# A change to a kernel

A Trainium2 kernel in raw Bass. Each change is traced through the code before it is run; then its result is given, and at the end why.

## The inputs

From the reference program:

~~~python
kernel_name = 'mk_adaln_d2_jaxref_r8_429ca6'
~~~

The reference program's inputs, by name, type and shape:

~~~text
L0_attn_x: float32 [32, 256, 128]
L0_attn_w_q: float32 [128, 128]
L0_attn_w_k: float32 [128, 128]
L0_attn_w_v: float32 [128, 128]
L0_attn_g_q: float32 [8]
L0_attn_g_k: float32 [8]
L0_attn_w_o: float32 [128, 128]
L0_attn_b_o: float32 [128]
L0_attn_gamma: float32 [128]
L0_attn_beta: float32 [128]
L0_ffn_controller: float32 [128, 32, 4]
L0_ffn_f1: float32 [128, 32, 4, 32]
L0_ffn_bias: float32 [32, 4, 32]
L0_ffn_f2: float32 [32, 4, 32, 128]
L0_c: float32 [32, 128]
L0_wmod: float32 [128, 768]
L1_attn_Wq: float32 [128, 128]
L1_attn_bq: float32 [128]
L1_attn_Wk: float32 [128, 128]
L1_attn_bk: float32 [128]
L1_attn_Wv: float32 [128, 128]
L1_attn_bv: float32 [128]
L1_attn_Wo: float32 [128, 128]
L1_attn_bo: float32 [128]
L1_ffn_w1_w: float32 [512, 128]
L1_ffn_w1_s: float32 [512]
L1_ffn_w2_w: float32 [512, 128]
L1_ffn_w2_s: float32 [512]
L1_ffn_h1_w: float32 [512, 512]
L1_ffn_h1_s: float32 [512]
L1_ffn_h2_w: float32 [512, 512]
L1_ffn_h2_s: float32 [512]
L1_ffn_w3_w: float32 [128, 512]
L1_ffn_w3_s: float32 [128]
L1_c: float32 [32, 128]
L1_wmod: float32 [128, 768]
~~~

## The kernel

This version passes the check below. Parts that the changes do not touch are left out, as marked.

~~~python
from contextlib import ExitStack
import numpy as np
import concourse.bass as bass
from concourse import mybir
F32 = mybir.dt.float32
F32R = mybir.dt.float32r
F16 = mybir.dt.float16
BF16 = mybir.dt.bfloat16
I32 = mybir.dt.int32
ALU = mybir.AluOpType
ACT = mybir.ActivationFunctionType
AX = mybir.AxisListType
P = 128
B = 32
# ... lines 15 to 36 left out
    for i in range(3):
        left = row - parts.sum(axis=0, dtype=np.float32)
        parts[i] = (left.view(np.uint32) & np.uint32(0xFFFF0000)).view(np.float32)
    return parts
def wait(eng, sem, n):
# ... lines 42 to 47 stand in the diff
    with eng.Fori(0, pair_count) as i:
        step(i * 2 + pair_first, pair_first % 2)
        step(i * 2 + (pair_first + 1), (pair_first + 1) % 2)
    for b in range(pair_first + 2 * pair_count, last + 1):
        step(b, b % 2)
def setup_phase(nc, ctx, dram, sbuf, psum):
# ... lines 54 to 75 left out
    with nc.Block() as block:
        @block.sync
        def _(sp):
# ... lines 79 to 83 left out
            for dst, src in dram["loads"]:
                sp.dma_start(dst, src).then_inc(weights_loaded, 16)
# ... lines 86 to 90 left out
        def _(act):
# ... lines 92 to 94 left out
        def _(pe):
# ... lines 96 to 106 left out
        def _(pool):
# ... lines 108 to 110 left out
        def _(dve):
# ... lines 112 to 147 left out
def attention_0(nc, ctx, dram, sbuf, psum):
# ... lines 149 to 153 left out
    def sb(name, shape, dt=F32):
        return ctx.enter_context(nc.sbuf_tensor("a0_" + name, shape, dt))
    X, ident, ident16 = sbuf["X"], sbuf["ident"], sbuf["ident16"]
# ... lines 157 to 180 left out
    SC = [psum[:, 1024 * i:1024 * (i + 1)] for i in range(2)]
    PO = psum[:, 2048:2048 + UNIT]
    PT, PQ = psum[:, 2560:3072], psum[:, 3072:3584]
# ... lines 184 to 201 left out
    def tiles(b):
        return X[:, bass.ds(b * TT, TT), :] if not isinstance(b, int) else X[:, b * TT:(b + 1) * TT, :]
    def tile(b, t):
        return X[:, bass.ds(b * TT + t, 1), :] if not isinstance(b, int) else X[:, b * TT + t:b * TT + t + 1, :]
    def rows_of(b, row, n):
        src = dram["table"]
        src = src[bass.ds(b, 1), row:row + n, :] if not isinstance(b, int) else src[b:b + 1, row:row + n, :]
        return src.rearrange("o r d -> (o r d)").partition_broadcast(P)
    def x_rows(b):
        src = dram["x"]
        return src[:, bass.ds(b * TT, TT), :] if not isinstance(b, int) else src[:, b * TT:(b + 1) * TT, :]
    def there(b):
        return not isinstance(b, int) or 0 <= b < B
    def up_to(n):
        return min(n, B) if isinstance(n, int) else n
    def every(eng, step):
        stepped(eng, -3, B + 1, 4, 12, step)
    with nc.Block() as block:
        @block.sync
        def _(sp):
# ... lines 222 to 241 left out
            for dst, src in dram["experts_loads"]:
                sp.dma_start(dst, src).then_inc(dram["experts_loaded"], 16)
            stepped(sp, 0, B - 1, 4, 12, step)
        @block.tensor
        def _(pe):
# ... lines 247 to 271 left out
            def turn_keys(n, p):
# ... lines 273 to 275 left out
                for t in range(TT):
                    for g in range(G):
                        last = nc.tensor.transpose(PT16[:, g * T + t * P:g * T + (t + 1) * P],
                                                   stack[p][:, 1, t * H + G * g:t * H + G * (g + 1), :, :].rearrange("p h s d -> p (h s d)"),
                                                   ident16[:, :])
                last.then_inc(kstack_psum, 1)
            def turn_queries(n, p):
                pe.wait_ge(kT_done, n + 1)
                for t in range(TT):
                    for g in range(G):
                        last = nc.tensor.transpose(PT16[:, g * T + t * P:g * T + (t + 1) * P],
                                                   stack[p][:, 0, t * H + G * g:t * H + G * (g + 1), :, :].rearrange("p h s d -> p (h s d)"),
                                                   ident16[:, :])
# ... lines 289 to 296 left out
            def scores(b, p, c):
# ... lines 298 to 302 left out
                for kb in range(TT):
                    for r in range(2):
                        rows = slice(32 * (r0 + r), 32 * (r0 + r) + 32)
                        last = nc.tensor.matmul(SC[c % 2][:, (TT * r + kb) * T:(TT * r + kb + 1) * T],
# ... lines 307 to 319 left out
            def project_out(n, p):
                pe.wait_ge(oT_done, n + 1)
                pe.wait_ge(wo_done, n + 1)
                pe.wait_ge(gT_done, up_to(n + 2))
                wait(pe, x_done, n)
# ... lines 325 to 330 stand in the diff
                        scores(b, p, 2 * pair)
                        scores(b, p, 2 * pair + 1)
                    if pair == 0:
                        if there(b - 1):
                            heads(b - 1, 1 - p, G - 1)
# ... lines 336 to 339 left out
                    elif there(b):
                        heads(b, p, pair - 1)
                    if pair == 1 and there(b + 1):
                        turn_keys(b + 1, 1 - p)
                    if pair == 2:
                        if there(b + 1):
                            turn_queries(b + 1, 1 - p)
                        if there(b):
                            turn_gates(b, p)
                    if pair == 3:
                        if there(b - 1):
# ... lines 351 to 356 stand in the diff
        def _(act):
            def square(n):
                act.wait_ge(qk_psum, n + 1)
                wait(act, norm2_done, n)
                nc.scalar.activation(squares[:, :, :].rearrange("p a d -> p (a d)"), PQ, ACT.Square).then_inc(squares_done, 1)
            def gate(n, p):
# ... lines 363 to 372 left out
                nc.scalar.activation(gate_q[p][:, :, :].rearrange("p t (v d) -> p (t v) d", d=HD),
                                     gate_tanh[:, 0, :, :].rearrange("p t v -> p (t v)").unsqueeze(2).broadcast_to([P, TT * H, HD]),
# ... lines 375 to 379 left out
            def prob(b, c):
                act.wait_ge(scores_ready, b * CHUNKS + (c + 1))
                wait(act, heads_done, b * G + (c // 2 - 1))
                nc.scalar.activation(probs[:, c % 4, :, :, 0:T].rearrange("p r k q -> p (r k) q"),
                                     SC[c % 2].rearrange("p (a q) -> p a q", q=T), ACT.Tanh,
# ... lines 385 to 397 left out
        def _(pool):
# ... lines 399 to 405 left out
            def modulate(n, p):
# ... lines 407 to 409 left out
                nc.gpsimd.tensor_tensor(scaled[:, :, :], xhat[:, :, :],
                                        mod_norm[p][:, 0:1, :].broadcast_to([P, TT, D]), ALU.mult).then_inc(scaled_done, 1)
                pool.wait_ge(scaled_done, n + 1)
                wait(pool, turned, n)
                nc.gpsimd.tensor_tensor(h[:, :, :], scaled[:, :, :],
                                        mod_norm[p][:, 1:2, :].broadcast_to([P, TT, D]), ALU.add).then_inc(h_done, 1)
# ... lines 416 to 419 left out
            def gate_out(n, p):
# ... lines 421 to 424 left out
                nc.gpsimd.tensor_tensor(tiles(n), tiles(n), mod_gate[p][:, 1:2, :].broadcast_to([P, TT, D]),
# ... lines 426 to 436 left out
        def _(dve):
# ... lines 438 to 448 left out
            def standardise(n, src, dst, mom, rstd, rstd_done, done):
                dve.wait_ge(rstd_done, n + 1)
                for t in range(TT):
                    last = nc.vector.tensor_scalar(dst[:, t, :], src(t), mom[:, t, 0:1], rstd[:, t:t + 1], ALU.subtract, ALU.mult)
# ... lines 453 to 511 left out
            def scale(n):
                dve.wait_ge(newton, n * RSQRT_STEPS + RSQRT_STEPS)
                wait(dve, stacks_done, n)
                nc.vector.tensor_tensor(qkn[:, :, :, :].rearrange("p k t (h d) -> p t k h d", d=HD),
                                        PQ.rearrange("p (t k h d) -> p t k h d", t=TT, k=2, d=HD),
                                        rnorm[:, :].rearrange("p (t k h) -> p t k h", t=TT, k=2).unsqueeze(4).broadcast_to([P, TT, 2, H, HD]),
# ... lines 518 to 546 left out
            def values(n, p):
# ... lines 548 to 550 left out
                nc.vector.tensor_tensor(vdiag[p], PV.rearrange("p (a r d) -> p a r d", r=G, d=HD),
                                        gate_k[:, :].rearrange("p (a r) -> p a r", r=G).unsqueeze(3).broadcast_to([P, TT * G, G, HD]),
# ... lines 553 to 628 left out
    with nc.Block() as block:
        @block.gpsimd
        def _(pool):
# ... lines 632 to 635 left out
CB_ = 8
NCHUNK = B // CB_
CG = CB_ * T // GT
# ... lines 639 to 642 left out
def score_bound(nc, ctx, dram, sbuf, psum):
    def sem(name):
        return dram["semaphores"].enter_context(nc.semaphore("s1_" + name))
    def sb(name, shape, dt=F32):
        return ctx.enter_context(nc.sbuf_tensor("s1_" + name, shape, dt))
# ... lines 648 to 686 left out
def experts_0(nc, ctx, dram, sbuf, psum):
    def sem(name):
        return dram["semaphores"].enter_context(nc.semaphore("e_" + name))
    def sb(name, shape, dt=F32):
        return ctx.enter_context(nc.sbuf_tensor("e_" + name, shape, dt))
    X, ident, minus_half, eps = (sbuf[k] for k in ("X", "ident", "minus_half", "eps"))
    ctrl, f1, f2, bias, tie, first_row = sbuf["experts"]
    mod_norm = [sb(f"mod_norm{i}", [P, 2, D]) for i in range(HB)]
    gates = sb("gates", [P, CB_, D])
# ... lines 696 to 701 left out
    takenT = sb("takenT", [P, 2 * CB_, T])
# ... lines 703 to 711 left out
    bank = [psum[:, 512 * i:512 * (i + 1)] for i in range(8)]
    B_HT, B_TAKEN = bank[0][:, 0:T], bank[0][:, T:2 * T]
    B_SCORE, B_OUT = bank[1][:, 0:T], bank[1][:, T:2 * T]
    B_TURN, B_SLOTS = bank[2:4], bank[4:8]
# ... lines 716 to 721 left out
    sent_psum, sent_done, inner_psum, inner_done, relued_done = map(
# ... lines 723 to 725 left out
    turned_back, givenT_dve, givenT_act, out_psum, delta_done, x_done = map(
        sem, ("turned_back", "givenT_dve", "givenT_act", "out_psum", "delta", "x_done"))
    bound_squares, bound_sums, bound_vector, bound_done = score_bound(nc, ctx, dram, sbuf, psum)
    TB_ = CB_ * TT
    LAG = CB_ + 1
    STEPS = B + LAG + 1
    QUARTERS = range(4, 8)
    def front(n):
        return 0 <= n < B
    def back(i):
        u = i - LAG
        return divmod(u, CB_) if 0 <= u < B else (None, None)
    def handed_before_score(i):
        u = min(max(i - LAG, 0), B)
        return CB_ * (u // CB_) + 2 * max(0, u % CB_ - 4)
    HALVED = [i for i in range(STEPS) if front(i - 1) and back(i)[1] in (2, 3)]
    def second_banks(m, r, half):
        if m == NCHUNK - 1 and r % 2:
            return [bank[4], bank[5]] if half else [bank[0], bank[1]]
        return [bank[6], bank[7]] if half else [bank[2], bank[3]]
# ... lines 746 to 749 left out
    with nc.Block() as block:
        @block.sync
        def _(sp):
# ... lines 753 to 756 left out
            def load_gates(m):
                wait(sp, delta_done, m * CB_)
                for j in range(CB_):
                    sp.dma_start(gates[:, j, :], rows_of(m * CB_ + j, ROW_GB0, 1)).then_inc(gates_loaded, 16)
# ... lines 761 to 763 left out
            for n in range(HB, B):
                if n % CB_ == 0 and n >= 3 * CB_:
                    load_gates(n // CB_ - 2)
# ... lines 767 to 770 left out
        def _(pe):
            def turn(i):
                wait(pe, turned_done, i)
                if front(i):
# ... lines 775 to 777 left out
                if front(i - 1):
                    wait(pe, takenT_done, i)
                    for t in range(TT):
                        last = nc.tensor.transpose(B_TAKEN[:, t * P:(t + 1) * P], takenT[:, (i - 1) % (2 * CB_), t * P:(t + 1) * P],
                                                   ident[:, :])
                last.then_inc(turned, 1)
            def score(i):
# ... lines 785 to 790 stand in the diff
            def send(i):
                wait(pe, turned_done, i + 1)
                wait(pe, sent_done, i - 1)
                wait(pe, given_act, max(0, (i - LAG - 4) // CB_ + 1) * ROUNDS)
                n = i - 1
# ... lines 796 to 801 left out
            def send_half(i, half):
                wait(pe, turned_done, i + 1)
                wait(pe, sent_done, i - 1)
                if half == 1:
                    wait(pe, half_psum, HALVED.index(i) + 1)
# ... lines 807 to 814 left out
            def first_matrices(m, r):
                wait(pe, sent_done, (m + 1) * CB_)
# ... lines 817 to 827 left out
            def second_matrices(i, m, r):
# ... lines 829 to 832 left out
                for half in range(2):
                    if alone and r == 1 and half == 0:
                        wait(pe, turned_done, B + 1)
                        wait(pe, takenT_done, B)
                        wait(pe, delta_done, m * CB_)
                    if alone and r == 1 and half == 1:
                        wait(pe, sent_done, B)
                    if r == 0 and half == 0:
                        wait(pe, inner_done, (m + 1) * ROUNDS)
                    if r == 0 and half == 1:
                        wait(pe, sent_done, min(i - 1, B))
# ... lines 844 to 859 left out
            def hand_back(m, j, choices):
                wait(pe, takenT_done, choices)
                wait(pe, delta_done, m * CB_ + j)
                for t in range(TT):
                    q = j * TT + t
                    wait(pe, (givenT_dve, givenT_act)[q % 2], m * (TB_ // 2) + (q // 2 + 1))
                    for g in range(TG):
                        tokens = slice(t * P + GT * g, t * P + GT * (g + 1))
                        last = nc.tensor.matmul(B_OUT[GT * g:GT * (g + 1), t * D:(t + 1) * D],
                                                takenT[:, (m * CB_ + j) % (2 * CB_), tokens], givenT[q % 4][:, g, :],
                                                start=True, stop=True)
                last.then_inc(out_psum, 1)
            wait(pe, w_loaded, 16 * len(dram["experts_loads"]))
            wait(pe, ties_ready, 1)
            for i in range(STEPS):
                m, s = back(i)
# ... lines 876 to 881 stand in the diff
                    first_matrices(m, 2 * s)
                    first_matrices(m, 2 * s + 1)
                if i == B + 1:
                    wait(pe, turned_done, B + 1)
                    bound_sums(pe)
                if s in (2, 3):
                    second_matrices(i, m, 2 * (s - 2))
                if s in QUARTERS:
                    turn_back(m, 4 * (s - 4))
                    turn_back(m, 4 * (s - 4) + 1)
                if i in HALVED:
                    send_half(i, 0)
                if front(i):
                    score(i)
                if i in HALVED:
# ... lines 897 to 908 stand in the diff
            for b in range(2):
                slot = (s0 + b) * NE + r * EB
                last = copy(given[m % 2][:, :, slot:slot + EB], second_banks(m, r, half)[b].rearrange("p (e g) -> p g e", g=CG))
            last.then_inc(done, 1)
        def turned_out(eng, copy, done, m, q):
            wait(eng, turned_back, m * TB_ + (q + 1))
            wait(eng, out_psum, m * CB_ + (q // TT - 1))
            copy(givenT[q % 4][:, :, :].rearrange("p g d -> p (g d)"), B_TURN[q % 2]).then_inc(done, 1)
        @block.scalar
        def _(act):
            def front_out(i):
# ... lines 920 to 922 left out
                part = slice(0 if front(i) else T, 2 * T if front(i - 1) else T)
                nc.scalar.copy(hT_taken[i % 2][:, part], bank[0][:, part]).then_inc(turned_done, 1)
            def sent_out(n):
                wait(act, sent_psum, n + 1)
                wait(act, turned_back, (n // CB_ - 1) * TB_)
                if n + 1 in HALVED:
# ... lines 929 to 931 left out
                for t in range(TT):
                    g0 = (n % CB_ * TT + t) * TG
                    last = nc.scalar.copy(sent[n // CB_ % 2][:, :, g0:g0 + TG].rearrange("p s (a b) -> p s a b", b=2), by_group[:, t])
                last.then_inc(sent_done, 1)
# ... lines 936 to 940 left out
            for i in range(STEPS):
# ... lines 942 to 949 left out
                if s in QUARTERS:
                    turned_out(act, nc.scalar.copy, givenT_act, m, 4 * (s - 4) + 1)
                if front(i - 1):
# ... lines 953 to 955 left out
                if s in QUARTERS:
                    turned_out(act, nc.scalar.copy, givenT_act, m, 4 * (s - 4) + 3)
        @block.gpsimd
        def _(pool):
# ... lines 960 to 965 left out
            def residual(n):
                wait(pool, delta_done, n + 1)
# ... lines 968 to 970 left out
            for i in range(STEPS):
                m, s = back(i)
                before, at = back(i - 1)
                if at in QUARTERS:
                    residual(before * CB_ + 2 * (at - 4) + 1)
                if s in QUARTERS:
                    residual(m * CB_ + 2 * (s - 4))
                if front(i + 3):
                    root(i + 3)
        @block.vector
        def _(dve):
# ... lines 982 to 1008 left out
            def choose(n):
# ... lines 1010 to 1015 left out
                wait(dve, out_psum, n - 2 * CB_ + 1)
                nc.vector.tensor_tensor(by_group(takenT[:, n % (2 * CB_), :]), by_group(B_SCORE),
                                        best[:, :].unsqueeze(2).broadcast_to([P, T // GT, GT]), ALU.is_equal).then_inc(takenT_done, 1)
            def add_bias(m, r):
                wait(dve, inner_psum, m * ROUNDS + (r + 1))
                wait(dve, relued_done, m * ROUNDS + (r - 1))
                nc.vector.tensor_tensor(inner[r % 2][:, :, :], B_TURN[r % 2].rearrange("p (e g) -> p e g", g=CG),
                                        bias[:, r * EB:(r + 1) * EB].unsqueeze(2).broadcast_to([P, EB, CG]), ALU.add).then_inc(inner_done, 1)
            def gate(m, j):
                wait(dve, gates_loaded, 16 * CB_ * (m + 1))
                n = m * CB_ + j
                wait(dve, out_psum, n + 1)
                wait(dve, x_done, n - 1)
                nc.vector.tensor_tensor(delta[n % 2][:, :, :], B_OUT.rearrange("p (t d) -> p t d", t=TT),
                                        gates[:, j:j + 1, :].broadcast_to([P, TT, D]), ALU.mult).then_inc(delta_done, 1)
# ... lines 1031 to 1037 left out
            for i in range(STEPS):
                m, s = back(i)
                before, at = back(i - 1)
                if at in QUARTERS:
# ... lines 1042 to 1051 left out
                if s in QUARTERS:
                    turned_out(dve, nc.vector.tensor_copy, givenT_dve, m, 4 * (s - 4))
                if front(i + 2):
                    modulate(i + 2)
                if front(i):
                    choose(i)
                if s in QUARTERS:
                    turned_out(dve, nc.vector.tensor_copy, givenT_dve, m, 4 * (s - 4) + 2)
                    gate(m, 2 * (s - 4))
                if front(i + 3):
# ... lines 1062 to 1067 left out
def attention_1(nc, ctx, dram, sbuf, psum, with_max):
# ... lines 1069 to 1073 left out
    def sb(name, shape, dt=F32):
        if name not in sbuf["a1"]:
            sbuf["a1"][name] = ctx.enter_context(nc.sbuf_tensor("a1_" + name, shape, dt))
        return sbuf["a1"][name]
    X, ident, minus_half, eps, modcol = (sbuf[k] for k in ("X", "ident", "minus_half", "eps", "modcol"))
# ... lines 1079 to 1091 left out
    SC = [psum[:, 1024 * i:1024 * (i + 1)] for i in range(2)]
    PO = psum[:, 2048:2560]
    PT, PQ = psum[:, 2560:3072], psum[:, 3072:3584]
# ... lines 1095 to 1103 left out
    heads_turned, oT_done, projected, delta_done, x_biased, x_done = map(
# ... lines 1105 to 1107 left out
    def tiles(b):
        return X[:, bass.ds(b * TT, TT), :] if not isinstance(b, int) else X[:, b * TT:(b + 1) * TT, :]
    def tile(b, t):
        return X[:, bass.ds(b * TT + t, 1), :] if not isinstance(b, int) else X[:, b * TT + t:b * TT + t + 1, :]
    def gate_rows(b):
        src = dram["table"]
        src = (src[bass.ds(b, 1), ROW_GA1:ROW_GA1 + 2, :] if not isinstance(b, int)
               else src[b:b + 1, ROW_GA1:ROW_GA1 + 2, :])
        return src.rearrange("o r d -> (o r d)").partition_broadcast(P)
    def mod(j, b):
        return modcol[:, j, bass.ds(b, 1)] if not isinstance(b, int) else modcol[:, j, b:b + 1]
    def is_last(b, back=0):
        return isinstance(b, int) and b >= B - back
# ... lines 1121 to 1127 left out
    def table(i, lo, hi):
        return rope[:, i, :, lo:hi].unsqueeze(2).broadcast_to([P, TT, 2 * H, hi - lo])
    round_piece, compare_piece, sum_piece = weight_check(nc, dram, sbuf)
    def sync(sp):
# ... lines 1132 to 1138 left out
        for dst, src in dram["ffn_loads"]:
            sp.dma_start(dst, src).then_inc(dram["ffn_loaded"], 16)
# ... lines 1141 to 1143 left out
    def tensor(pe):
# ... lines 1145 to 1161 left out
        def turn_stack(n, k):
# ... lines 1163 to 1167 left out
            src, dst = (kstack, kstack, qstack, qstack)[k], (PT, PQ)[k % 2]
            for i in range(2):
                g = 2 * (k % 2) + i
                for t in range(TT):
                    last = nc.tensor.transpose(dst[:, i * T + t * P:i * T + (t + 1) * P].bitcast(F32R),
# ... lines 1173 to 1175 left out
        def maxima(b, p):
# ... lines 1177 to 1179 left out
            for c in range(CHUNKS):
                t, r0, g0 = c // G, c // 2 % 2 * 2, c % 2 * 2
                wait(pe, rowmax_done, b * CHUNKS + (c - 1))
                for g in range(2):
                    for r in range(2):
                        rows = slice(32 * (r0 + r), 32 * (r0 + r) + 32)
                        last = nc.tensor.matmul(SC[c % 2][:, (2 * r + g) * T:(2 * r + g + 1) * T],
# ... lines 1187 to 1190 left out
            for t in range(TT):
                last = nc.tensor.transpose(SC[0][:, t * P:(t + 1) * P], maxstack[:, t, :].bitcast(F32), ident[:, :])
            last.then_inc(max_turned, 1)
            pe.wait_ge(maxT_done, b + 1)
        def scores(b, p, c):
# ... lines 1196 to 1203 left out
            for kb in range(TT):
                for r in range(2):
                    rows = slice(32 * (r0 + r), 32 * (r0 + r) + 32)
                    dst = SC[c % 2][:, (TT * r + kb) * T:(TT * r + kb + 1) * T]
                    last = nc.tensor.matmul(dst, kT[p][rows, g, kb * P:(kb + 1) * P], qT[p][rows, g, :],
                                            start=True, stop=not with_max)
                    if with_max:
                        last = nc.tensor.matmul(dst, sel[:, G * g + r0 + r, :], maxT[:, :], start=False, stop=True)
# ... lines 1212 to 1224 left out
        def turn_sums(n):
            pe.wait_ge(sums_done, n + 1)
            wait(pe, delta_done, n)
# ... lines 1228 to 1242 left out
        def step(b, p):
            first, more, projects = isinstance(b, int) and b == 0, not is_last(b, 1), not is_last(b, 2)
# ... lines 1245 to 1282 left out
    def scalar(act):
        def stacks_out(n, p, k):
            act.wait_ge(stacks_psum, n * 4 + (STACK_ORDER.index(k) + 1))
            wait(act, scores_ready, n * CHUNKS - CHUNKS)
            dst = (kT if k == 1 else qT)[p]
            nc.scalar.copy(dst[:, 2:4, :].rearrange("p g k -> p (g k)"), PQ).then_inc(odd_out, 1)
# ... lines 1289 to 1292 left out
        def prob(b, c):
            act.wait_ge(scores_ready, b * CHUNKS + (c + 1))
            wait(act, heads_done, b * G + (c // 2 - 1))
            nc.scalar.activation(probs[:, c % 4, :, :, :].rearrange("p r k q -> p (r k q)"), SC[c % 2], ACT.Exp,
                                 scale=float(np.float32(1.0) / np.sqrt(np.float32(HD))) / SPLIT_SCALE ** 2).then_inc(probs_ready, 1)
        def step(b, p):
            first, more = isinstance(b, int) and b == 0, not is_last(b, 1)
# ... lines 1300 to 1315 left out
    def gpsimd(pool):
# ... lines 1317 to 1329 left out
        def bias_x(n, p):
            pool.wait_ge(mod_gate_loaded[p], n * 8 + (16 - 8 * p))
            pool.wait_ge(xhat_done, n + 1)
            nc.gpsimd.tensor_tensor(tiles(n), tiles(n), mod_gate[p][:, 1:2, :].broadcast_to([P, TT, D]),
# ... lines 1334 to 1348 left out
    def vector(dve):
# ... lines 1350 to 1371 left out
        def add_biases(n):
# ... lines 1373 to 1375 left out
            nc.vector.tensor_tensor(qk[:, :, :, :].rearrange("p t h d -> p t (h d)"), PQ.rearrange("p (t c) -> p t c", t=TT),
                                    bqk[:, :].unsqueeze(1).broadcast_to([P, TT, 2 * D]), ALU.add).then_inc(qk_done, 1)
# ... lines 1378 to 1389 left out
        def split(n):
# ... lines 1391 to 1398 left out
            def twice(i):
                return turned_qk[:, i, :, :].unsqueeze(2).broadcast_to([P, TT * H, 2, HD])
# ... lines 1401 to 1405 left out
        def stacks_out(n, p, k):
            dve.wait_ge(stacks_psum, n * 4 + (STACK_ORDER.index(k) + 1))
            wait(dve, scores_ready, n * CHUNKS - CHUNKS)
            dst = (kT if k == 0 else qT)[p]
            nc.vector.tensor_copy(dst[:, 0:2, :].rearrange("p g k -> p (g k)"), PT).then_inc(even_out, 1)
# ... lines 1411 to 1414 left out
        def divide(n):
# ... lines 1416 to 1421 left out
            nc.vector.tensor_tensor(heads_out_tok[:, :, :], by_head[:, :, 0:HD],
                                    recip[:, :].unsqueeze(2).broadcast_to([P, TT * H, HD]), ALU.mult).then_inc(heads_tok_done, 1)
        def residual(n, p):
# ... lines 1425 to 1427 left out
            nc.vector.tensor_tensor(delta[:, :, :], PP[:, T:2 * T].rearrange("p (t d) -> p t d", t=TT),
                                    mod_gate[p][:, 0:1, :].broadcast_to([P, TT, D]), ALU.mult).then_inc(delta_done, 1)
            dve.wait_ge(delta_done, n + 1)
            dve.wait_ge(x_biased, n + 1)
            nc.vector.tensor_tensor(tiles(n), tiles(n), delta[:, :, :], ALU.add).then_inc(x_done, 1)
        def maxima(b):
            for c in range(CHUNKS):
# ... lines 1435 to 1439 left out
                nc.vector.tensor_reduce(by_group[:, r0:r0 + 2, g0:g0 + 2], SC[c % 2].rearrange("p (r g k) -> p r g k", r=2, g=2),
# ... lines 1441 to 1449 left out
            nc.vector.tensor_copy(maxT[:, :], SC[0][:, 0:T]).then_inc(maxT_done, 1)
        def step(b, p):
            first, more, projects = isinstance(b, int) and b == 0, not is_last(b, 1), not is_last(b, 2)
# ... lines 1453 to 1503 left out
def attention_1_bounded(nc, ctx, dram, sbuf, psum):
# ... lines 1505 to 1509 left out
    def sb(name, shape, dt=F32):
        if name not in sbuf["a1"]:
            sbuf["a1"][name] = ctx.enter_context(nc.sbuf_tensor("a1_" + name, shape, dt))
        return sbuf["a1"][name]
    X, ident, ident16, minus_half, eps, modcol = (sbuf[k] for k in ("X", "ident", "ident16", "minus_half", "eps", "modcol"))
# ... lines 1515 to 1529 left out
    SC = [psum[:, 1024 * i:1024 * (i + 1)] for i in range(2)]
    PO = psum[:, 2048:2560]
    PT, PQ = psum[:, 2560:3072], psum[:, 3072:3584]
# ... lines 1533 to 1546 left out
    def tiles(b):
        return X[:, bass.ds(b * TT, TT), :] if not isinstance(b, int) else X[:, b * TT:(b + 1) * TT, :]
    def tile(b, t):
        return X[:, bass.ds(b * TT + t, 1), :] if not isinstance(b, int) else X[:, b * TT + t:b * TT + t + 1, :]
    def gate_rows(b):
        src = dram["table"]
        src = (src[bass.ds(b, 1), ROW_GA1:ROW_GA1 + 2, :] if not isinstance(b, int)
               else src[b:b + 1, ROW_GA1:ROW_GA1 + 2, :])
        return src.rearrange("o r d -> (o r d)").partition_broadcast(P)
    def mod(j, b):
        return modcol[:, j, bass.ds(b, 1)] if not isinstance(b, int) else modcol[:, j, b:b + 1]
    def there(b):
        return not isinstance(b, int) or 0 <= b < B
    def table(i, lo, hi):
        return rope[:, i, :, lo:hi].unsqueeze(2).broadcast_to([P, TT, 2 * H, hi - lo])
# ... lines 1562 to 1564 left out
    def sync(sp):
# ... lines 1566 to 1573 left out
        for dst, src in dram["ffn_loads"]:
            sp.dma_start(dst, src).then_inc(dram["ffn_loaded"], 16)
        stepped(sp, 0, B - 1, 4, 12, step)
    def tensor(pe):
# ... lines 1578 to 1590 left out
        def project_v(n, p):
            pe.wait_ge(hT_done, n + 2 if not (isinstance(n, int) and n + 2 > B) else B)
# ... lines 1593 to 1595 left out
        def turn_keys(n, p):
            pe.wait_ge(stacks_done, n + 1)
            pe.wait_ge(qk_done, n + 2 if not (isinstance(n, int) and n + 2 > B) else B)
            for t in range(TT):
                for g in range(G):
                    src = kstack[p][:, t * H + G * g:t * H + G * (g + 1), :, :].rearrange("p h s d -> p (h s d)")
                    last = nc.tensor.transpose(PQ16[:, g * T + t * P:g * T + (t + 1) * P], src, ident16[:, :])
            last.then_inc(kstack_psum, 1)
        def turn_queries(n, p):
            pe.wait_ge(values_done, n + 1)
            for t in range(TT):
                for g in range(G):
                    src = qstack[p][:, t * H + G * g:t * H + G * (g + 1), :, :].rearrange("p h s d -> p (h s d)")
                    last = nc.tensor.transpose(PT16[:, g * T + t * P:g * T + (t + 1) * P], src, ident16[:, :])
            last.then_inc(qstack_psum, 1)
        def scores(b, p, c):
# ... lines 1612 to 1616 left out
            for kb in range(TT):
                for r in range(2):
                    rows = slice(32 * (r0 + r), 32 * (r0 + r) + 32)
                    last = nc.tensor.matmul(SC[c % 2][:, (TT * r + kb) * T:(TT * r + kb + 1) * T],
# ... lines 1621 to 1645 left out
                                           heads_out_tok[:, t * H:(t + 1) * H, :].rearrange("p h d -> p (h d)"), ident[:, :])
            last.then_inc(heads_turned, 1)
        def project_out(n, p):
            pe.wait_ge(oT_done, n + 1)
            pe.wait_ge(wo_done, n + 1)
# ... lines 1651 to 1656 stand in the diff
                    scores(b, p, 2 * pair)
                    scores(b, p, 2 * pair + 1)
                if pair == 0:
                    if there(b - 1):
                        heads(b - 1, 1 - p, G - 1)
# ... lines 1662 to 1665 left out
                elif there(b):
                    heads(b, p, pair - 1)
                if pair == 1:
# ... lines 1669 to 1672 left out
                if pair == 2:
                    if there(b + 1):
                        turn_queries(b + 1, 1 - p)
                    if there(b - 1):
                        turn_heads(b - 1)
                if pair == 3:
                    if there(b - 1):
# ... lines 1680 to 1685 stand in the diff
            act.wait_ge(heads_turned, n + 1)
            wait(act, projected, n)
            nc.scalar.copy(oT[:, :], PP[:, 0:T]).then_inc(oT_done, 1)
        def prob(b, c):
            act.wait_ge(scores_ready, b * CHUNKS + (c + 1))
            wait(act, heads_done, b * G + (c // 2 - 1))
            nc.scalar.activation(probs[:, c % 4, :, :, :].rearrange("p r k q -> p (r k q)"), SC[c % 2], ACT.Exp,
                                 scale=float(np.float32(1.0) / np.sqrt(np.float32(HD))) / SPLIT_SCALE ** 2).then_inc(probs_ready, 1)
        def step(b, p):
# ... lines 1695 to 1699 left out
            if isinstance(b, int) and 0 <= b < PIECES:
                round_piece(act, b)
            if isinstance(b, int) and 0 <= b - LATE < PIECES:
                sum_piece(act, b - LATE)
        every(act, step)
    def gpsimd(pool):
# ... lines 1706 to 1718 left out
        def gate(n, p):
# ... lines 1720 to 1723 left out
            nc.gpsimd.tensor_tensor(tiles(n), tiles(n), mod_gate[p][:, 1:2, :].broadcast_to([P, TT, D]),
                                    ALU.add).then_inc(x_biased, 1)
        def step(b, p):
# ... lines 1727 to 1732 left out
            if isinstance(b, int) and 0 <= b + 1 - LATE < PIECES:
                compare_piece(pool, b + 1 - LATE)
        every(pool, step)
    def vector(dve):
# ... lines 1737 to 1758 left out
        def add_biases(n):
# ... lines 1760 to 1762 left out
            nc.vector.tensor_tensor(qk[:, :, :, :].rearrange("p t h d -> p t (h d)"), PQ.rearrange("p (t c) -> p t c", t=TT),
                                    bqk[:, :].unsqueeze(1).broadcast_to([P, TT, 2 * D]), ALU.add).then_inc(qk_done, 1)
# ... lines 1765 to 1783 left out
        def twice(i):
            return turned_qk[:, i, :, :].unsqueeze(2).broadcast_to([P, TT * H, 2, HD])
# ... lines 1786 to 1807 left out
        def divide(n):
# ... lines 1809 to 1814 left out
            nc.vector.tensor_tensor(heads_out_tok[:, :, :], by_head[:, :, 0:HD],
                                    recip[:, :].unsqueeze(2).broadcast_to([P, TT * H, HD]), ALU.mult).then_inc(heads_tok_done, 1)
# ... lines 1817 to 1850 left out
def attention_1_setup(nc, ctx, dram, sbuf, psum):
    vpad = sbuf["vpad1"]
    zeroed = dram["semaphores"].enter_context(nc.semaphore("s1_zeroed"))
    with nc.Block() as block:
        @block.gpsimd
        def _(pool):
# ... lines 1857 to 1865 left out
        def _(dve):
            nc.vector.tensor_copy(sbuf["ident_r"][:, :], sbuf["ident"][:, :])
FT = 512
FTT = FT // P
# ... lines 1870 to 1876 left out
def ffn_1(nc, ctx, dram, sbuf, psum, split):
# ... lines 1878 to 1882 left out
    def sb(name, shape, dt=F32):
        if name not in sbuf["ffn"]:
            sbuf["ffn"][name] = ctx.enter_context(nc.sbuf_tensor("ffn_" + name, shape, dt))
        return sbuf["ffn"][name]
    X, ident, minus_half, eps, modcol = (sbuf[k] for k in ("X", "ident", "minus_half", "eps", "modcol"))
# ... lines 1888 to 1896 left out
    bank = [psum[:, 512 * i:512 * (i + 1)] for i in range(8)]
# ... lines 1898 to 1907 left out
    def tile(n, t):
        return X[:, bass.ds(n * FTT + t, 1), :][:, 0, :] if not isinstance(n, int) else X[:, n * FTT + t, :]
    def tiles(n):
        return X[:, bass.ds(n * FTT, FTT), :] if not isinstance(n, int) else X[:, n * FTT:(n + 1) * FTT, :]
    def col(ap, n, i):
        return ap[:, bass.ds(n * FB + i, 1)] if not isinstance(n, int) else ap[:, n * FB + i:n * FB + i + 1]
# ... lines 1914 to 1923 left out
    def is_last(n, back=0):
        return isinstance(n, int) and n >= NT - back
    def pair(m):
        return bank[2 + 2 * (m % 2)], bank[3 + 2 * (m % 2)]
# ... lines 1928 to 1934 left out
    def sync(sp):
        def store(n):
            sp.wait_ge(x_done, n + 1)
            dst = dram["out"]
            dst = dst[:, bass.ds(n * FTT, FTT), :] if not isinstance(n, int) else dst[:, n * FTT:(n + 1) * FTT, :]
            sp.dma_start(dst, tiles(n)).then_inc(dram["out_stored"], 16)
        stepped_tiles(sp, store)
        sp.wait_ge(dram["out_stored"], 16 * NT)
    def tensor(pe):
# ... lines 1944 to 1949 left out
        def product(dst, layer, w0, k, first, last):
            parts = (hi, lo) if split else (full,)
            for i, part in enumerate(parts):
                ins = nc.tensor.matmul(dst, weights[:, w0:w0 + P], part[layer][:, k, :],
                                       start=first and i == 0, stop=last and i == len(parts) - 1)
            return ins
        def turn(n):
# ... lines 1957 to 1959 left out
            for t in range(FTT):
                last = nc.tensor.transpose(bank[6][:, t * P:(t + 1) * P], xhat[:, t, :], ident[:, :])
            last.then_inc(turned, 1)
        def gates(n, m):
# ... lines 1964 to 1966 left out
            first, second = pair(m)
            product(first, 0, W1 + m * P, 0, True, True)
            product(second, 0, W2 + m * P, 0, True, True).then_inc(psum_done[0], 1)
        def last_layer(n):
            wait(pe, y_done, n)
            for k in range(KH):
                value_ready(3, n, k)
                last = product(bank[7], 3, W3 + k * D, k, k == 0, k == KH - 1)
            last.then_inc(psum_done[3], 1)
        def hidden(layer, n, w0, m):
# ... lines 1977 to 1983 left out
            for k in range(KH):
                if m == 0:
                    value_ready(layer, n, k)
                last = product(bank[m % 2], layer, w0 + k * HID + m * P, k, k == 0, k == KH - 1)
            last.then_inc(psum_done[layer], 1)
        def turn_back(n):
            pe.wait_ge(y_done, n + 1)
            pe.wait_ge(full_done[0], n + 4 if not is_last(n, 3) else NT)
            for t in range(FTT):
                last = nc.tensor.transpose(bank[6][:, t * P:(t + 1) * P], y[:, t * P:(t + 1) * P], ident[:, :])
            last.then_inc(turned_back, 1)
        def step(n):
            first, gated_next, norms = isinstance(n, int) and n == 0, not is_last(n, 1), not is_last(n, 2)
# ... lines 1997 to 2003 left out
                if m == 1 and norms:
                    turn(n + 2)
            for m in range(KH):
                hidden(2, n, H2, m)
# ... lines 2008 to 2016 stand in the diff
    def scalar(act):
        def high(n, k):
            act.wait_ge(full_done[1], n * KH + (k + 1))
            wait(act, psum_done[1], n * KH)
            nc.scalar.copy(hi[1][:, k, :], full[1][:, k, :]).then_inc(hi_done[1], 1)
        def gate(n, m):
            act.wait_ge(psum_done[0], n * KH + (m + 1))
            wait(act, gated_done, n * KH + (m - 1))
            nc.scalar.activation(tanh[:, m % 2, :], pair(m)[0], ACT.Tanh, scale=scales[:, 0, m:m + 1]).then_inc(tanh_done, 1)
        def gelu(layer, n, m):
            act.wait_ge(psum_done[layer], n * KH + (m + 1))
            wait(act, psum_done[layer + 1], n * sums[layer + 1])
            nc.scalar.activation(full[layer + 1][:, m, :], bank[m % 2], ACT.Gelu,
                                 scale=scales[:, 1 + layer, m:m + 1]).then_inc(full_done[layer + 1], 1)
            if split:
                nc.scalar.activation(hi[layer + 1][:, m, :], bank[m % 2], ACT.Gelu,
# ... lines 2033 to 2088 left out
    def vector(dve):
# ... lines 2090 to 2109 left out
        def modulate(n):
            dve.wait_ge(turned, n + 1)
            wait(dve, psum_done[0], n * KH)
            for i in range(FB):
                last = nc.vector.tensor_scalar(full[0][:, 0, i * T:(i + 1) * T], bank[6][:, i * T:(i + 1) * T],
# ... lines 2115 to 2119 left out
        def gate(n, m):
            dve.wait_ge(tanh_done, n * KH + (m + 1))
            wait(dve, full_done[1], n * KH + (m - 1))
            nc.vector.scalar_tensor_tensor(out=gated[:, m % 2, :], in0=tanh[:, m % 2, :], scalar=1.0, in1=pair(m)[0],
# ... lines 2124 to 2126 left out
            nc.vector.scalar_tensor_tensor(out=full[1][:, m, :], in0=pair(m)[1], scalar=scales[:, 1, m:m + 1],
                                           in1=gated[:, m % 2, :], op0=ALU.mult, op1=ALU.mult).then_inc(full_done[1], 1)
        def y_out(n):
            dve.wait_ge(psum_done[3], n + 1)
            wait(dve, turned_back, n)
            for i in range(FB):
                last = nc.vector.tensor_scalar(y[:, i * T:(i + 1) * T], bank[7][:, i * T:(i + 1) * T],
                                               col(out_scale, n, i), None, ALU.mult)
            last.then_inc(y_done, 1)
        def residual(n):
            dve.wait_ge(turned_back, n + 1)
            nc.vector.tensor_tensor(tiles(n), tiles(n), bank[6].rearrange("p (t d) -> p t d", t=FTT), ALU.add).then_inc(x_done, 1)
        def step(n):
            first, gated_next, norms = isinstance(n, int) and n == 0, not is_last(n, 1), not is_last(n, 2)
# ... lines 2141 to 2190 left out
def ffn_1_setup(nc, ctx, dram, sbuf, psum):
    def sem(name):
        return dram["semaphores"].enter_context(nc.semaphore("s2_" + name))
    def sb(name, shape, dt=F32):
        return ctx.enter_context(nc.sbuf_tensor("s2_" + name, shape, dt))
    ident, scales, raw, lost_sums = (sbuf[k] for k in ("ident", "scales", "raw_scales", "lost_sums"))
    moved, reduced, worst_done = map(sem, ("moved", "reduced", "worst"))
    worst, total = sb("worst", [P, 1]), sb("total", [1, 1])
    with nc.Block() as block:
        @block.tensor
# ... lines 2201 to 2206 stand in the diff
            nc.vector.tensor_reduce(worst[:, :], lost_sums[:, :], AX.X, ALU.max).then_inc(worst_done, 1)
            dve.wait_ge(dram["ffn_loaded"], 16 * len(dram["ffn_loads"]))
            nc.vector.tensor_scalar(scales[:, 0, :], raw[:, 0, :], 0.5, None, ALU.mult)
            nc.vector.scalar_tensor_tensor(out=scales[:, 1, :], in0=raw[:, 0, :], scalar=0.5, in1=raw[:, 1, :], op0=ALU.mult, op1=ALU.mult)
# ... lines 2211 to 2216 left out
def adaln_program(nc, ins, out):
    with ExitStack() as ctx:
        def sb(name, shape, dt=F32):
            return ctx.enter_context(nc.sbuf_tensor(name, shape, dt))
        psum_all = ctx.enter_context(nc.psum_tensor("psum_all", [P, 8 * 512], F32))
        psum = psum_all[:, :]
        X = sb("X", [P, B * TT, D])
        sbuf = {
            "X": X, "ident": sb("ident", [P, P]), "ident16": sb("ident16", [P, P], F16),
# ... lines 2226 to 2256 left out
        with ExitStack() as layer:
            def sbe(name, shape, dt=F32):
                return layer.enter_context(nc.sbuf_tensor(name, shape, dt))
# ... lines 2260 to 2265 left out
            with ExitStack() as part:
                def sb0(name, shape, dt=F32):
                    return part.enter_context(nc.sbuf_tensor(name, shape, dt))
# ... lines 2269 to 2272 left out
                dram["loads"] += [
# ... lines 2274 to 2276 left out
                    (sbuf["ident16"][:, :], ins["ident16"]),
# ... lines 2278 to 2286 left out
        with ExitStack() as layer:
            def sb2(name, shape, dt=F32):
                return layer.enter_context(nc.sbuf_tensor(name, shape, dt))
# ... lines 2290 to 2298 left out
            with ExitStack() as part:
                def sb1(name, shape, dt=F32):
                    return part.enter_context(nc.sbuf_tensor(name, shape, dt))
# ... lines 2302 to 2311 left out
                with nc.Block() as block:
                    @block.sync
                    def _(sp):
                        either(sp, small, "sync", bounded, general)
                    @block.tensor
                    def _(pe):
                        either(pe, small, "tensor", bounded, general)
                    @block.scalar
                    def _(act):
                        either(act, small, "scalar", bounded, general)
                    @block.gpsimd
                    def _(pool):
                        either(pool, small, "gpsimd", bounded, general)
                    @block.vector
                    def _(dve):
# ... lines 2327 to 2329 left out
            with ExitStack() as part:
# ... lines 2331 to 2333 left out
                with nc.Block() as block:
                    @block.sync
                    def _(sp):
                        either(sp, fits, "sync", exact, general)
                    @block.tensor
                    def _(pe):
                        either(pe, fits, "tensor", exact, general)
                    @block.scalar
                    def _(act):
                        either(act, fits, "scalar", exact, general)
                    @block.gpsimd
                    def _(pool):
                        either(pool, fits, "gpsimd", exact, general)
                    @block.vector
                    def _(dve):
                        either(dve, fits, "vector", exact, general)
DEBUG = {}
def kernel(**inputs):
# ... lines 2352 to 2365 left out
    def by_head(w, heads):
        return w.reshape(*w.shape[:-1], H, HD)[..., heads, :].reshape(w.shape)
    def inputs_first(w):
        return c(w.T.reshape(-1, P, w.shape[0]).transpose(1, 0, 2).reshape(P, -1))
# ... lines 2370 to 2372 left out
    arrays = {
# ... lines 2374 to 2395 left out
        "ident": np.eye(P, dtype=f32), "ident16": np.eye(P, dtype=np.float16),
    }
    nc = bacc.Bacc("TRN2", target_bir_lowering=False, num_devices=1)
    ins = {k: nc.dram_tensor(f"in_{k}", v.shape, mybir.dt.from_np(v.dtype), kind="ExternalInput").ap() for k, v in arrays.items()}
    out = nc.dram_tensor("out", a["L0_attn_x"].shape, F32, kind="ExternalOutput").ap()
    adaln_program(nc, ins, out)
    return run_bass_kernel_spmd(nc, [{f"in_{k}": v for k, v in arrays.items()}], core_ids=[0]).results[0]["out"]
~~~

## The check

Each version is built for the chip and then run in the instruction-level simulator with its race detector on. The run must end, and the outputs must be finite and agree with the reference within bounds. A version can fail by a data race, a semaphore race, a deadlock, NaN or inf, wrong values, a read of memory that it has not written, or a refusal by the build. The simulator fills memory that was never written with NaN and refuses most reads of bytes that still belong to an earlier tile.

## Change 1, to the kernel above

~~~diff
--- before.py
+++ after.py
@@ -42,6 +42,9 @@
     if isinstance(n, int) and n <= 0:
         return
     eng.wait_ge(sem, n)
+def keep_busy(nc, dst, ident16, n):
+    for _ in range(n):
+        nc.tensor.matmul(dst, ident16[:, :], ident16[:, :].unsqueeze(1).broadcast_to([P, dst.shape[1] // P, P]), start=True, stop=True)
 def stepped(eng, first, last, pair_first, pair_count, step):
     for b in range(first, pair_first):
         step(b, b % 2)
@@ -325,6 +328,9 @@
                 for t in range(TT):
                     last = nc.tensor.matmul(PP[:, t * D:(t + 1) * D], oT[:, t * P:(t + 1) * P], wo_gated[p][:, :], start=True, stop=True)
                 last.then_inc(projected, 1)
+            def spare(b, pair):
+                places = {(-3, 3): 4, (-2, 0): 18, (-2, 3): 4, (-1, 0): 2, (-1, 1): 4, (-1, 2): 8, (B, 3): 24}
+                return places.get((b, pair), 0) if isinstance(b, int) else 0
             def step(b, p):
                 for pair in range(CHUNKS // 2):
                     if there(b):
@@ -351,6 +357,8 @@
                             project_out(b - 1, 1 - p)
                         if there(b + 3):
                             turn(b + 3)
+                    keep_busy(nc, SC[0][:, 0:512], ident16, spare(b, pair))
+            keep_busy(nc, SC[0][:, 0:512], ident16, 24)
             pe.wait_ge(wg_done, 2)
             every(pe, step)
         @block.scalar
@@ -785,6 +793,8 @@
                 wait(pe, turned_done, i + 1)
                 wait(pe, takenT_done, i)
                 wait(pe, delta_done, handed_before_score(i))
+                if i in HALVED:
+                    keep_busy(nc, B_OUT, sbuf["ident16"], 2)
                 nc.tensor.matmul(B_SCORE, ctrl[:, :], hT_taken[i % 2][:, 0:T], start=True, stop=False)
                 nc.tensor.matmul(B_SCORE, part_rows[:, :], tie_parts[:, :].unsqueeze(1).broadcast_to([P, T // GT, GT]),
                                  start=False, stop=True).then_inc(logits_psum, 1)
@@ -876,6 +886,8 @@
                 before, at = back(i - 1)
                 if i <= B:
                     turn(i)
+                if i < LAG:
+                    keep_busy(nc, bank[2], sbuf["ident16"], 1)
                 if at in QUARTERS:
                     hand_back(before, 2 * (at - 4) + 1, min(i, B))
                 if s in (0, 1):
@@ -897,12 +909,16 @@
                     send_half(i, 1)
                 elif front(i - 1):
                     send(i)
+                if i < LAG:
+                    keep_busy(nc, bank[2], sbuf["ident16"], 1 if i else 12)
                 if s in (2, 3):
                     second_matrices(i, m, 2 * (s - 2) + 1)
                 if s in QUARTERS:
                     turn_back(m, 4 * (s - 4) + 2)
                     turn_back(m, 4 * (s - 4) + 3)
                     hand_back(m, 2 * (s - 4), min(i + 1, B))
+            wait(pe, sent_done, B)
+            keep_busy(nc, bank[4], sbuf["ident16"], 36)
         def results_out(eng, copy, done, m, r, s0):
             half = s0 // 2
             wait(eng, given_psum[half], m * ROUNDS + (r + 1))
@@ -1651,6 +1667,9 @@
             for t in range(TT):
                 last = nc.tensor.matmul(PP[:, T + t * D:T + (t + 1) * D], oT[:, t * P:(t + 1) * P], wo_gated[p][:, :], start=True, stop=True)
             last.then_inc(projected, 1)
+        def spare(b, pair):
+            places = {(-3, 3): 3, (-2, 0): 10, (-2, 3): 10, (-1, 1): 2, (-1, 2): 10, (B, 3): 20}
+            return places.get((b, pair), 0) if isinstance(b, int) else 0
         def step(b, p):
             for pair in range(CHUNKS // 2):
                 if there(b):
@@ -1680,6 +1699,7 @@
                         project_out(b - 1, 1 - p)
                     if there(b + 3):
                         turn(b + 3)
+                keep_busy(nc, SC[0][:, 0:512], ident16, spare(b, pair))
         every(pe, step)
     def scalar(act):
         def oT_out(n):
@@ -2008,9 +2028,12 @@
                 if m == 1 and not first:
                     turn_back(n - 1)
         turn(0)
+        keep_busy(nc, bank[0], sbuf["ident16"], 12)
         for m in range(KH):
             gates(0, m)
+            keep_busy(nc, bank[0], sbuf["ident16"], 2)
         turn(1)
+        keep_busy(nc, bank[0], sbuf["ident16"], 4)
         stepped_tiles(pe, step)
         last_layer(NT - 1)
         turn_back(NT - 1)
@@ -2201,6 +2224,7 @@
         def _(pe):
             pe.wait_ge(worst_done, 1)
             nc.tensor.matmul(psum[0:1, 0:P], worst[:, :], ident[:, :], start=True, stop=True).then_inc(moved, 1)
+            keep_busy(nc, psum[:, 512:1024], sbuf["ident16"], 16)
         @block.vector
         def _(dve):
             dve.wait_ge(dram["summed"], PIECES)
~~~

### Trace

1. Hunks in order.
- `keep_busy`: n matmuls of `ident16` by itself, `start=True, stop=True`, no increment.
- attention_0: `spare` table; fills of `SC[0][:, 0:512]` (bank 0) per pair, and 24 ahead of `pe.wait_ge(wg_done, 2)`.
- experts `score`: 2 fills of `B_OUT` (bank 1, upper half) for i in `HALVED`.
- experts, i < `LAG`: fills of `bank[2]` after `turn` and after `send`.
- experts tail: `wait(pe, sent_done, B)` and 36 fills of `bank[4]`.
- attention_1_bounded: `spare` table, fills of bank 0.
- ffn_1 prologue: 12, 2 per gate and 4 fills of `bank[0]`.
- ffn_1_setup: 16 fills of `psum[:, 512:1024]`, bank 1.

2. Operand legality. Stationary `ident16[:, :]` is [128,128] fp16; moving is `unsqueeze(1).broadcast_to([P, dst.shape[1] // P, P])`. For 512 columns that is [128,4,128]; for `B_OUT` (T = 256) it is [128,2,128]. The output is fp32 in PSUM. `bank[i]` is exactly 512 fp32, 2 KiB, and `SC[0][:, 0:512]` is bank 0 exactly, so no output crosses a bank. A 2-D output with a 3-D broadcast moving operand already stands in the `part_rows` matmul to `B_SCORE`. Both operands are fp16, so dtypes match. Legal.

3. Who writes `ident16` before the first fill? The tile is made in `adaln_program` beside `X`, outside the layer stacks, so it lives to the end. Its load is in `dram["loads"]`, sent by the setup `sync` body with `.then_inc(weights_loaded, 16)`. The new 24 fills come before `wg_done`, so that wait no longer covers them. The wait on `weights_loaded` is in left-out lines. The printed name is a plain one in `setup_phase`, while loads that finish in a later phase use `dram["experts_loaded"]` and `dram["ffn_loaded"]`; this points to a wait inside the setup block, but it is not printed. This stays the weakest access. Later phases read `ident16` long after the transposes of attention_0.

4. attention_0 fills at b < 0. At (-3,3), (-2,0), (-2,3), (-1,0..2), `if there(b)` is false, so no `scores` has been issued and no `prob` reads `SC[0]`. The other printed regions are PO at 2048, PT at 2560, PQ at 3072; bank 0 is apart from them. The places of PV and PP are left out; in the steady state bank 0 is held by scores. The next `scores(0, 0, 0)` starts on the same PE queue, and the Trainium skill's TensorE page states that matmuls start and complete in program order. `spare` returns 0 for a loop register, and `stepped(eng, -3, B + 1, 4, 12, step)` passes ints for -3..3 and for the tail, so every key of the table is met as an int.

5. attention_0 at (B,3), 24 fills. Could ACT still read `SC[0]` for `prob(31, 6)`? At b = 32, pair 0, `heads(b - 1, 1 - p, G - 1)` multiplies the probabilities of chunks 6 and 7 of batch 31, which only exist after `prob(31, 6)` and `prob(31, 7)` raised `probs_ready`. ACT is a strict FIFO and the increment is on the activation. The exact wait of `heads` is left out, yet the passing product needs it. By pair 3 bank 0 has no reader.

6. `score` fills in `B_OUT`. `HALVED` requires front(i-1) and s in (2,3): i = 11, 12 (m=0), 19, 20 (m=1), 27, 28 (m=2); m=3 would be i = 35, where front(34) is false. The fills stand after `wait(pe, delta_done, handed_before_score(i))`. For i = 19, u = 10, the value is 8*1 + 2*max(0, 2-4) = 8: batches 0..7 have been gated, so DVE's read of `B_OUT` for j = 7 is over. That last `hand_back(0, 7)` was issued at i = 17 (`at` = 7). For i = 11 the value is 0, and no hand-back has yet happened.

7. The other half of bank 1 matters too, since a bank conflict goes by bank and quadrant. DVE reads `B_SCORE` in `choose(i-1)`; `wait(pe, takenT_done, i)` stands before the fill and choose increments once per batch at its last read. The fill clears has_written over the bank, but the next `B_SCORE` group opens with `start=True` after it and no open group is split. `second_banks` gives bank 1 only to m = 3, outside `HALVED`. Closed.

8. `bank[2]` for i = 0..8. Readers are `add_bias` (B_TURN[0]), `turned_out`, and `results_out`. All begin with a back step: back(9) = (0,0) is the first with a value. At i = 8 the second fill precedes `first_matrices(0, 0)` on the same queue, and `add_bias` waits for `inner_psum`. `send` fills the `B_SLOTS` banks 4..7 by name; its body is left out. `bound_sums` is issued at i = 33. No reader overlaps.

9. Tail on `bank[4]`. `sent_done` gets one increment per n in 0..31, total 32 = B, so the wait can be met; ACT's sends do not depend on the tail. The last `sent_out` read is covered. The other reader is `results_out` with m = 3, odd r, half 1: `[bank[4], bank[5]]`, copied into `given[1]`. The loop's later `turn_back(3, ...)` transposes `given[1]`, and the transposes for q = 0..15 need every slot, so both copies have finished before those reads; the wait lines themselves are left out. The 36 fills follow all of these on the queue.

10. attention_1_bounded. Same geometry: PO, PT, PQ start at 2048 and up; no maxima pass exists here. The keys with b < 0 precede any `scores`; (B,3) follows `heads(B-1, .., G-1)` at pair 0. Same closing as steps 4 and 5. The general variant is untouched.

11. ffn_1. `gates(0, m)` writes `pair(m)`, banks 2..5; `turn` writes bank 6. Bank 0 is read by ACT `gelu` only after `psum_done[layer]` from `hidden`, which begins in `stepped_tiles`. So all prologue fills have no reader, and `hidden` overwrites with `first`. In ffn_1_setup, the moved value is in bank 0 (`psum[0:1, 0:P]`) while the fills go to columns 512..1023, bank 1, so the concurrent read of bank 0 does not collide.

12. Phase borders. Fills carry no increment. After each, another engine reads that bank only after a later signalled PE matmul there, and PE completes in order. Readers of the earlier phase are parted by the `nc.Block()` end; how that end drains is not printed.

13. Forecast. Each fill lands where no reader is live, counts stay as they were, and the single new wait is reachable. The riskiest access is the first 24 fills in attention_0, reading `ident16` ahead of `wg_done`; the load's `weights_loaded` increment in setup, with its wait unprinted, is what must close it. A race there is the main doubt. A pass is more likely.

Verdict before the run: it passes the check (chance of passing: 84 in 100).

### Result

The version passed the check.

## Why change 1 passed

A near version failed with a data race:

~~~text
PsumBankConflict: PSUM bank conflict (core 0): DVE READ(psum_all) and the earlier PE WRITE(psum_all) both use PSUM bank 1, partitions 0-31, and nothing orders them: the earlier instruction is PE instruction #3135 and engine DVE is only synchronized with PE instructions through #3111.
Prior Instruction I-3666 :  PE Matmult out=[dt.float32@psum_all_set+768:[[4096, 128], [1, 256]]] in=[dt.float16@ident16_set:[[128, 128], [0, 2], [1, 128]], dt.float16@ident16_set:[[128, 128], [1, 128]]] start_tensor_calc=True stop_tensor_calc=True tile_size=(128, 128) tile_position=(0, 0) 
[cut]
~~~

From that version to this one:

~~~diff
--- before.py
+++ after.py
@@ -794,4 +794,6 @@
                 wait(pe, takenT_done, i)
                 wait(pe, delta_done, handed_before_score(i))
+                if i in HALVED:
+                    keep_busy(nc, B_OUT, sbuf["ident16"], 2)
                 nc.tensor.matmul(B_SCORE, ctrl[:, :], hT_taken[i % 2][:, 0:T], start=True, stop=False)
                 nc.tensor.matmul(B_SCORE, part_rows[:, :], tie_parts[:, :].unsqueeze(1).broadcast_to([P, T // GT, GT]),
@@ -885,7 +887,6 @@
                 if i <= B:
                     turn(i)
-                if front(i) and s not in (0, 1, *QUARTERS):
-                    wait(pe, delta_done, (m or 0) * CB_)
-                    keep_busy(nc, B_OUT, sbuf["ident16"], 2)
+                if i < LAG:
+                    keep_busy(nc, bank[2], sbuf["ident16"], 1)
                 if at in QUARTERS:
                     hand_back(before, 2 * (at - 4) + 1, min(i, B))
@@ -909,10 +910,8 @@
                 elif front(i - 1):
                     send(i)
-                if front(i) and s not in (0, 1, *QUARTERS):
-                    keep_busy(nc, B_OUT, sbuf["ident16"], 2 if i else 24)
+                if i < LAG:
+                    keep_busy(nc, bank[2], sbuf["ident16"], 1 if i else 12)
                 if s in (2, 3):
                     second_matrices(i, m, 2 * (s - 2) + 1)
-                    if front(i):
-                        keep_busy(nc, B_OUT, sbuf["ident16"], 2)
                 if s in QUARTERS:
                     turn_back(m, 4 * (s - 4) + 2)
~~~

The riskiest fills are those in `B_OUT` inside `score`. They share PSUM bank 1 with `B_SCORE`, which DVE reads in `choose`. Two lines keep them right: `wait(pe, takenT_done, i)` stands ahead of them, so `choose(i - 1)` has finished reading. The next read, `choose(i)`, follows the later `B_SCORE` matmul that carries `.then_inc(logits_psum, 1)`, and the Trainium skill states that matmuls complete in issue order. `wait(pe, delta_done, handed_before_score(i))` covers the reads of `B_OUT` by DVE's `gate`.

The near version filled `B_OUT` after `score` and `send`, with `2 if i else 24`, and again after `second_matrices`. By then `logits_psum` had released DVE, and nothing held the fills back. The message shows a PE write at offset 768 with 256 columns, which is `B_OUT`, against a DVE read of bank 1. DVE is synchronized through #3111 and the write is #3135: exactly 24 apart. That fits the 24 fills at i = 0, where no `send` is issued. The reader is likely `choose(0)` on `B_SCORE`; its own instruction is cut.

The deciding rule is in the message and the skill's PSUM page: two engines may not use one bank and quadrant unordered, even at disjoint columns. The fills for `i < LAG` now go to `bank[2]`, whose printed readers start with the back steps at i = 9.

On a chip. No chip run of this version is shown, and a pass in the simulator leaves that open.

The trace in hindsight. The forecast was right. Step 7 decided it: it treated bank 1 as shared with `B_SCORE` and named `wait(pe, takenT_done, i)`. It left the other side, `logits_psum` on the later matmul, to the general words of step 12. Recounted: `HALVED` is 11, 12, 19, 20, 27, 28, and `handed_before_score(19)` is 8. Step 3 guessed at the `weights_loaded` wait; the pass settles it for the simulator's race detector. Step 5 on the waits in `heads`, step 9 on the copies into `given[1]`, and step 12 on the block end also rested on left-out lines, as did the unprinted banks of PV, PP and `bound_sums`; the run reported no conflict there.

To carry over. When filler matmuls go into a spare part of a PSUM bank, check the other engines' reads and writes of the whole bank in the quadrants that the fills write: each fill must be ordered after the previous such access, by a wait as here or by a draining barrier such as the `nc.Block()` end between phases, and the next such access must be ordered after the fill, by such a barrier or by a wait for an increment that covers the fill, as one on a later matmul does.
